# A change to a kernel

A Trainium2 kernel in Tile. Each change is traced through the code before it is run; then its result is given, and at the end why.

## The inputs

From the reference program:

~~~python
kernel_name = 'mk_macaron_d1_jaxref_r4_7f045b'
~~~

The reference program's inputs, by name, type and shape:

~~~text
L0_attn_hidden: float32 [8, 1024, 256]
L0_attn_Wk: float32 [64, 256]
L0_attn_Wv: float32 [64, 256]
L0_attn_Wq: float32 [64, 256]
L0_attn_Wo: float32 [256, 64]
L0_attn_ckw: float32 [64, 4]
L0_attn_ckb: float32 [64]
L0_attn_cvw: float32 [64, 4]
L0_attn_cvb: float32 [64]
L0_attn_cqw: float32 [64, 4]
L0_attn_cqb: float32 [64]
L0_attn_mW1: float32 [64, 64]
L0_attn_mW2: float32 [64, 64]
L0_attn_aW: float32 [64, 256]
L0_attn_ab: float32 [64]
L0_attn_eW: float32 [64, 256]
L0_attn_eb: float32 [64]
L0_attn_tW: float32 [64, 256]
L0_attn_tb: float32 [64]
L0_attn_norm_g: float32 [256]
L0_attn_gW: float32 [256, 256]
L0_attn_gb: float32 [256]
L0_ffn_gate_w: float32 [256, 8]
L0_ffn_w1: float32 [8, 256, 1024]
L0_ffn_w2: float32 [8, 1024, 256]
~~~

## The kernel

This version passes the check below. Parts that the changes do not touch are left out, as marked.

~~~python
import re
from contextlib import ExitStack
from types import SimpleNamespace
import concourse.bass as bass
import concourse.tile as tile
from concourse import mybir
from concourse.masks import make_identity, make_upper_triangular
from concourse._compat import with_exitstack
F32 = mybir.dt.float32
I32 = mybir.dt.int32
AF = mybir.ActivationFunctionType
ALU = mybir.AluOpType
AX = mybir.AxisListType
PSUM = bass.MemoryType.PSUM
DRAM = bass.MemoryType.DRAM
P = 128
B, S, H = 8, 1024, 256
NT = B * S
NI = NT // P
D = 64
NC = S // P
NP = 4
E, F, CAP = 8, 1024, 320
NS = 3
FC = F // P
LN_EPS = 1e-5
EPS = 1e-6
class Shared:
    def __init__(self, ctx, tc, gate_w):
        self.tc, self.nc = tc, tc.nc
        nc = self.nc
        self.engines = {e.engine for e in (nc.tensor, nc.vector, nc.scalar, nc.gpsimd)}
        cp = ctx.enter_context(tc.tile_pool(name="const", bufs=1))
        self.cp = cp
        self.ones = cp.tile([P, P], F32, name="ones")
        nc.gpsimd.memset(self.ones, 1.0)
        self.gw = cp.tile([P, 2, E], F32, name="gw")
        nc.sync.dma_start(self.gw, gate_w.rearrange("(c p) e -> p c e", p=P))
        self.ident = cp.tile([P, P], F32, name="ident")
        make_identity(nc, self.ident)
        self.center(self.gw)
        self.tri = cp.tile([P, P], F32, name="tri")
        make_upper_triangular(nc, self.tri)
        self.ntri = cp.tile([P, P], F32, name="ntri")
        nc.gpsimd.tensor_tensor(self.ntri, self.ones, self.tri, ALU.subtract)
        self.before = cp.tile([P, P], F32, name="before")
        nc.gpsimd.tensor_tensor(self.before, self.tri, self.ident, ALU.subtract)
        nc.gpsimd.memset(self.before[0:D, D:P], 0.0)
        self.nhalf = cp.tile([P, 16], F32, name="nhalf")
        nc.gpsimd.memset(self.nhalf, -0.5)
        self.second = self.Routed(cp, "b", lambda ap: ap.rearrange("p (b c) -> p c b", c=NC))
        self.rank = cp.tile([P, E, 1], F32, name="rank")
        for e in range(E):
            nc.gpsimd.memset(self.rank[:, e, :], float(E - e))
        self.jrow = cp.tile([P, NS * P], F32, name="jrow")
        self.jcol = cp.tile([P, NS], F32, name="jcol")
        exact = dict(allow_small_or_imprecise_dtypes=True)
        nc.gpsimd.iota(self.jrow, pattern=[[1, NS * P]], base=0, channel_multiplier=0, **exact)
        nc.gpsimd.iota(self.jcol, pattern=[[P, NS]], base=0, channel_multiplier=1, **exact)
        nc.gpsimd.tensor_scalar(self.jrow[:, CAP:], self.jrow[:, CAP:], float(-D), None, ALU.add)
        nc.gpsimd.tensor_scalar(self.jcol[D:, 2:3], self.jcol[D:, 2:3], float(-D), None, ALU.add)
        self.rows = cp.tile([P, 2, NS], F32, name="rows")
        nc.gpsimd.memset(self.rows[:, 0, :], 1.0)
        nc.gpsimd.memset(self.rows[:, 0, 2:3], 2.0)
        nc.gpsimd.memset(self.rows[:, 1, :], 0.0)
        nc.gpsimd.memset(self.rows[D:, 1, 2:3], 1.0)
    def idle(self, ps, n):
        for _ in range(n):
            self.nc.tensor.matmul(ps[:, : NS * P], lhsT=self.ident, rhs=self.jrow, start=True, stop=True)
    class Routed:
        def __init__(self, pool, name, by_tile=lambda ap: ap):
            self.dl = pool.tile([P, E, NI], F32, name=f"dl_{name}")
            self.mask = pool.tile([P, E, NI], F32, name=f"mask_{name}")
            self.r16 = pool.tile([P, NI], F32, name=f"r16_{name}")
            self.by_tile = by_tile
# ... lines 76 to 79 left out
    def inv_std(self, t, st, out):
        g, n = self.nc.gpsimd, t.shape[2]
        g.tensor_tensor(t[:, 0], st[:, :, 1], st[:, :, 4], ALU.subtract)
        g.tensor_tensor(t[:, 2], st[:, :, 2], st[:, :, 5], ALU.add)
        g.tensor_tensor(t[:, 0], t[:, 0], t[:, 0], ALU.mult)
        g.tensor_scalar(t[:, 0], t[:, 0], 64.0, H * LN_EPS, ALU.mult, ALU.add)
        g.tensor_tensor(t[:, 0], t[:, 0], t[:, 2], ALU.add)
        g.tensor_tensor(out, t[:, 0], self.nhalf[:, :n], ALU.pow)
    def center(self, gw):
        nc = self.nc
        self.gwc = self.cp.tile([P, 2, 32], F32, name="gwc")
        nc.gpsimd.memset(self.gwc, 0.0)
        off = self.cp.tile([P, 1, E], F32, name="off")
        with self.tc.tile_pool(name="cn_p", bufs=1, space=PSUM) as pp:
            ps = pp.tile([P, E], F32, name="ps")
            for k in range(2):
                nc.tensor.matmul(ps, lhsT=self.ones, rhs=gw[:, k, :], start=(k == 0), stop=(k == 1))
            nc.vector.tensor_scalar(off[:, 0, :], ps, -16.0 / H, None, ALU.mult)
        nc.vector.scalar_tensor_tensor(
            self.gwc[:, :, :E], gw, 16.0, off.to_broadcast([P, 2, E]), ALU.mult, ALU.add
        )
    def choose(self, pool, dl, mask, ranked=None, cut=lambda ap: ap):
        nc = self.nc
        n = dl.shape[2]
        full = [P, E, n]
# ... lines 105 to 109 left out
        nc.vector.tensor_tensor(dl, dl, top[:, 0:1, :].to_broadcast(full), ALU.subtract)
        nc.vector.scalar_tensor_tensor(
            ranked, dl, -(2.0**-25), self.rank.to_broadcast(full), ALU.is_ge, ALU.mult
        )
        nc.vector.tensor_reduce(top[:, 1, :], by_e(ranked), AX.X, ALU.max)
        first = cut(top[:, 1:2, :])
        nc.vector.tensor_tensor(mask, cut(ranked), first.to_broadcast(list(mask.shape)), ALU.is_equal)
class Slots:
    def __init__(self, sh, pool, bank, dr, routed):
        self.sh, self.pool, self.bank, self.dr, self.routed = sh, pool, bank, dr, routed
        self.get = pool.tile([P, E, NS], I32, name="get")
        self.put = pool.tile([P, E, NS], I32, name="put")
        self.dg = pool.tile([P, E // 2, P + 1], F32, name="dg")
        sh.nc.gpsimd.memset(self.dg[:, :, P : P + 1], float(P))
        prev = pool.tile([P, E, NI], F32, name="prev")
        sh.nc.gpsimd.memset(prev[:, :, 0:1], 0.0)
        sh.nc.vector.tensor_copy(prev[:, :, 1:], routed.mask[:, :, : NI - 1])
        flat = lambda m: m.rearrange("p e i -> p (e i)")
        self.mask, self.prev = flat(routed.mask), flat(prev)
    def exps(self):
        dl = self.routed.dl
        self.sh.nc.scalar.activation(dl, dl, AF.Exp)
    def totals(self):
        self.tot = self.pool.tile([P, 2, NI], F32, name="tot")
        self.sh.nc.vector.tensor_reduce(
            self.tot[:, 0], self.routed.dl.rearrange("p e i -> p i e"), AX.X, ALU.add
        )
    def gates(self):
        nc, routed, tot = self.sh.nc, self.routed, self.tot
        nc.vector.reciprocal(tot[:, 0], tot[:, 0])
        nc.vector.tensor_tensor(routed.by_tile(tot[:, 1]), tot[:, 0], routed.r16, ALU.mult)
        self.by_row = tot[:, 1]
    def spread(self):
        nc = self.sh.nc
        t_ps = self.bank("t", "t_ps")
        nc.tensor.transpose(t_ps[:NI, :P], self.by_row, self.sh.ident)
        g = self.pool.tile([NI, P], F32, name="gates")
        nc.scalar.activation(g, t_ps[:NI, :P], AF.Copy, scale=0.5 * 16.0)
        self.gate = self.dr.tile([NT, 1], F32, name="gate_d")
        nc.sync.dma_start(self.gate.rearrange("(i p) o -> i (p o)", p=P), g)
    def begin(self, q, tag, between=lambda n: None):
        nc, sh, pool = self.sh.nc, self.sh, self.pool
        d_ps = self.bank(tag, "d_ps")
        two = slice(q * P, (q + 1) * P)
        nc.tensor.matmul(d_ps[:, :P], lhsT=self.mask[:, two], rhs=sh.tri, start=True, stop=False)
        nc.tensor.matmul(d_ps[:, :P], lhsT=self.prev[:, two], rhs=sh.ntri, start=False, stop=True)
        dg = self.dg[:, q, :]
        nc.scalar.copy(dg[:, :P], d_ps[:, :P])
        between(1)
        b_ps = self.bank(tag, "b_ps")
        nc.tensor.matmul(b_ps[:, 0:1], lhsT=sh.before, rhs=dg[:, P - 1 : P], start=True, stop=True)
        between(1)
# ... lines 162 to 164 left out
    def counts(self, q):
        nc = self.sh.nc
        self.count = [
            self.bank("t", "r_ps")[:, : NS * (P + 1)].rearrange("p (s r) -> p s r", s=NS)
# ... lines 169 to 180 left out
    def tokens(self, e):
        for _ in self.in_two(e):
            pass
    def in_two(self, e):
        nc, sh, pool = self.sh.nc, self.sh, self.pool
        rv = self.count[e % 2]
        tok = pool.tile([P, NS], F32, tag="tok", name="tok", bufs=2)
        upto = pool.tile([P, NS, P], F32, tag="upto", name="upto", bufs=2)
        for a, b in ((0, 1), (1, NS)) if e == 0 else ((0, NS),):
            t, rows = tok[:, a:b], [P, b - a, P]
            nc.vector.tensor_tensor(
                upto[:, a:b], rv[:, a:b, :P], sh.jcol[:, a:b].unsqueeze(2).to_broadcast(rows), ALU.is_le
            )
            nc.vector.tensor_reduce(t, upto[:, a:b], AX.X, ALU.add)
            yield
            nc.vector.scalar_tensor_tensor(t, t, float(-P), rv[:, a:b, P], ALU.add, ALU.add)
            nc.vector.tensor_scalar(self.get[:, e, a:b], t, float(NT - 1), None, ALU.min)
# ... lines 198 to 227 stand in the diff
    with ExitStack() as st:
        rp = st.enter_context(tc.tile_pool(name=f"{name}_r", bufs=1))
        ep = st.enter_context(tc.tile_pool(name=f"{name}_e", bufs=2))
        pp = st.enter_context(tc.tile_pool(name=f"{name}_p", bufs=2, space=PSUM))
        bank = lambda tag, name: pp.tile([P, 512], F32, tag=tag, name=name)
        slots = Slots(sh, rp, bank, dr, routed)
        dst_h = dst.rearrange("n (h d) -> (n h) d", h=2)
        def gather(e):
            xg = ep.tile([P, NS, H], F32, tag="xg", name="xg", bufs=4)
            for s in range(NS):
                nc.gpsimd.indirect_dma_start(
                    out=xg[:, s, :],
                    out_offset=None,
                    in_=src,
                    in_offset=bass.IndirectOffsetOnAxis(ap=slots.get[:, e, s : s + 1], axis=0),
                )
            return xg
        def gate_of(e):
            gate = ep.tile([P, NS], F32, tag="gate", name="gate", bufs=4)
            for s in range(NS):
                nc.gpsimd.indirect_dma_start(
                    out=gate[:, s : s + 1],
                    out_offset=None,
                    in_=slots.gate,
                    in_offset=bass.IndirectOffsetOnAxis(ap=slots.get[:, e, s : s + 1], axis=0),
                )
            return gate
        def center(xg, some=range(NS), xn=None):
            if xn is None:
                xn = ep.tile([P, NS, H], F32, tag="xn", name="xn")
            for s in some:
                ln = ep.tile([P, 8], F32, tag="ln", name="ln", bufs=4)
                nc.vector.bn_stats(ln[:, :6], xg[:, s, :])
# ... lines 261 to 278 stand in the diff
            nc.vector.tensor_tensor(t[:, 3], v[:, 2], t[:, 2], ALU.subtract)
            return t
        def keep(n):
            if n:
# ... lines 283 to 293 stand in the diff
                )
# ... lines 295 to 323 stand in the diff
            def relu(self, f, a=0):
                h = self.hT[:, f, a:]
                nc.scalar.activation(h, h, AF.Relu, scale=-1.0)
        st.enter_context(tc.manual_schedule(engines=sh.engines))
        keep(idle)
        slots.begin(0, "y", keep)
        slots.exps()
        slots.counts(0)
        rows, gates, xn = [], [], {}
# ... lines 333 to 398 stand in the diff
            py = bank("y", "py")
            xh = ep.tile([P, P], F32, tag="xh", name="xh")
            order = [f for f in range(FC) if f != FC - 2] + [FC - 2]
            for f in order:
                for h in range(2):
                    nc.tensor.matmul(
                        py[h * D : (h + 1) * D, :P],
                        lhsT=hT[:, f, 2 * P :],
                        rhs=b[:, f, h * P : (h + 1) * P],
                        start=(f == order[0]),
                        stop=(f == order[-1]),
                        skip_group_check=True,
                    )
            search(e, 0)
            for h in range(2):
                part = slice(h * D, (h + 1) * D)
# ... lines 415 to 420 stand in the diff
                out_offset=bass.IndirectOffsetOnAxis(ap=slots.put[:, e, 2:3], axis=0),
                in_=xh,
                in_offset=None,
# ... lines 424 to 431 stand in the diff
                    nc.tensor.matmul(
                        py[:, :H],
                        lhsT=hT[:, f, s * P : (s + 1) * P],
                        rhs=b[:, f, :],
                        start=(f == 0),
                        stop=(f == FC - 1),
                    )
# ... lines 439 to 446 stand in the diff
                    in_=xo[:, s, :],
                    in_offset=None,
                    bounds_check=NT - 1,
                    oob_is_err=False,
                )
def first_router(sh, rp, pool, src, routed):
    nc, tc = sh.nc, sh.tc
    G, T = 4, 4
    n = G * T
    s_v = src.rearrange("(i p) d -> p i d", p=P)
    with ExitStack() as st:
        pp = st.enter_context(tc.tile_pool(name="fr_p", bufs=4, space=PSUM))
        rows = []
        for i in range(0, NI, n):
            xt = rp.tile([P, n, H], F32, tag="xt", name="xt", bufs=NI // n)
            for g in range(G):
                nc.sync.dma_start(xt[:, g * T : (g + 1) * T, :], s_v[:, i + g * T : i + (g + 1) * T, :])
            rows.append(xt)
        for i in range(0, NI, n):
            xt = rows[i // n]
            for h in range(2):
# ... lines 468 to 470 left out
                for j in range(n // 2):
                    nc.vector.bn_stats(s6[:, j, :], xt[:, h * n // 2 + j, :])
# ... lines 473 to 475 left out
            for g in range(G):
                xT = pool.tile([P, 2, T * P], F32, tag="xT", name="xT", bufs=6)
                for c in range(2):
                    pt = pp.tile([P, T * P], F32, tag="t", name="pt")
                    for t in range(T):
                        nc.tensor.transpose(
                            pt[:, t * P : (t + 1) * P], xt[:, g * T + t, c * P : (c + 1) * P], sh.ident
                        )
                    nc.scalar.copy(xT[:, c, :], pt)
                xTs.append(xT)
            for c in range(2):
                for g in range(G):
# ... lines 488 to 496 left out
            nc.scalar.copy(lt, pl)
            pb = pp.tile([P, T * P], F32, tag="b", name="pb", bufs=2)
            for t in range(T):
                nc.tensor.transpose(pb[:, t * P : (t + 1) * P], lt[:, t * P : (t + 1) * P], sh.ident)
            for g in range(G):
                tiles = slice(i + g * T, i + (g + 1) * T)
                nc.vector.tensor_tensor(
                    routed.dl[:, :, tiles],
                    pb.rearrange("p (t g e) -> p g e t", t=T, g=G)[:, g, :E, :],
                    routed.r16[:, tiles].unsqueeze(1).to_broadcast([P, E, T]),
# ... lines 507 to 510 left out
    return rows
def copied(sh, rows, i, dst):
    n = NI // len(rows)
    d_v = dst.rearrange("(i p) d -> p i d", p=P)
    for g in range(0, n, 4):
        sh.nc.sync.dma_start(d_v[:, i * n + g : i * n + g + 4, :], rows[i][:, g : g + 4, :])
class Memory:
    def __init__(self, ctx, sh, i, x1, x2, out):
        self.sh, self.nc = sh, sh.nc
# ... lines 520 to 523 left out
        self.pool = ctx.enter_context(tc.tile_pool(name="at", bufs=2))
        self.outs = ctx.enter_context(tc.tile_pool(name="at_o", bufs=2))
        self.psum = ctx.enter_context(tc.tile_pool(name="at_p", bufs=2, space=PSUM))
        self.dram = ctx.enter_context(tc.tile_pool(name="at_d", bufs=2, space=DRAM))
# ... lines 528 to 531 left out
        def twice(name, cols, srcs):
            t = cp.tile([P, len(srcs), cols], F32, name=name)
            for r in range(2):
                for n, src in enumerate(srcs):
# ... lines 536 to 541 left out
        nc.sync.dma_start(self.w3[:, :, 3 * D : 4 * D], w_gt[:, :, H:])
        nc.sync.dma_start(self.w3[:, :, 4 * D :], w_in[:, :, 4 * D :])
        self.wg = const("wg", [P, 2, H], w_gt[:, :, 0:H])
        bg = const("bg", [P, 1, H], i["b_gt"][:, 0:H].partition_broadcast(P))
        self.bt = twice("bt", 1, [i["b_gt"][:, H:].rearrange("o d -> d o")])[:, 0, :]
        self.cw = twice("cw", 5, [i["conv"][0:D, 0, :], i["conv"][D:P, 0, :], i["conv"][0:D, 1, :]])
        self.bae = const("bae", [P, 1], i["b_ae"])
        ng = const("ng", [P, 1, H], i["norm_g"].partition_broadcast(P).unsqueeze(1))
        for w, n in ((self.w3, 6 * D), (self.wg, H)):
            ps = self.bank("pre", 2)
            for k in range(2):
                nc.tensor.matmul(ps[:, :n], lhsT=sh.ones, rhs=w[:, k, :], start=(k == 0), stop=(k == 1))
            for k in range(2):
                nc.vector.scalar_tensor_tensor(w[:, k, :], ps[:, :n], -1.0 / H, w[:, k, :], ALU.mult, ALU.add)
        nc.vector.tensor_scalar(self.w3, self.w3, 16.0, None, ALU.mult)
        nc.vector.scalar_tensor_tensor(
            self.wg, self.wg, 16.0, ng.to_broadcast([P, 2, H]), ALU.mult, ALU.mult
        )
        nc.vector.scalar_tensor_tensor(bg, bg, 1.0 / 16.0, ng, ALU.mult, ALU.mult)
        nc.vector.tensor_tensor(self.wg, self.wg, bg.to_broadcast([P, 2, H]), ALU.add)
        self.wo = twice("wo", H, [i["w_o"]])[:, 0, :]
# ... lines 563 to 575 left out
        nc.vector.tensor_copy(self.diag, sh.ident.unsqueeze(1).to_broadcast([P, B, P]))
# ... lines 577 to 579 left out
        st, n2 = self.new_state(), self.new_n2()
        nc.gpsimd.memset(st[:, :, :, 1], 0.0)
        for layer in range(2):
            nc.vector.tensor_copy(st[:, :, layer, 0, :], mw[:, layer : layer + 1, :].to_broadcast([P, NP, D]))
        nc.vector.tensor_copy(n2, mw[:, 2:3, :].to_broadcast([P, NP, D]))
        self.u = [SimpleNamespace(xt={}, kv={}, xr={}, gate={}, xo={}, lo={}, ms={}, rs={}, po={}, lo16={}, xrT={}) for _ in range(NC)]
        self.u[0].st, self.u[0].n2 = st, n2
        self.half = [slice(D * r, D * (r + 1)) for r in range(2)]
    def new_state(self):
        return self.pool.tile([P, NP, 2, 2, D], F32, tag="st", name="st")
    def new_n2(self):
        return self.pool.tile([P, NP, D], F32, tag="n2", name="n2")
    def bank(self, tag, bufs):
        return self.psum.tile([P, 512], F32, tag=tag, name=tag, bufs=bufs)
    def pre(self):
        return self.bank("pre", 2)
    def tail(self):
        return self.bank("tail", 2)
    def one(self):
        return self.bank("core1", 2)
# ... lines 600 to 609 left out
    def inv_std(self, st, n, tag):
        t = self.new(f"{tag}_t", (P, 4, n))
        g = self.nc.gpsimd
        g.tensor_tensor(t[:, 0], st[:, :, 1], st[:, :, 4], ALU.subtract)
        g.tensor_tensor(t[:, 1], st[:, :, 1], st[:, :, 4], ALU.add)
        g.tensor_tensor(t[:, 2], st[:, :, 2], st[:, :, 5], ALU.add)
        g.tensor_tensor(t[:, 0], t[:, 0], t[:, 0], ALU.mult)
        g.tensor_scalar(t[:, 0], t[:, 0], 64.0, H * LN_EPS, ALU.mult, ALU.add)
        g.tensor_tensor(t[:, 0], t[:, 0], t[:, 2], ALU.add)
        g.tensor_tensor(t[:, 3], t[:, 0], self.sh.nhalf[:, :n], ALU.pow)
        return t[:, 3], t[:, 1]
    def load(self, c, u, h):
        u.xt[h] = self.new("xt", (P, NP, H), bufs=3)
        self.nc.scalar.dma_start(u.xt[h], self.x1[c, :, NP * h : NP * (h + 1), :])
    def lx(self, c, u, n):
        self.once(u, "lx", lambda: self.new("lx_st", (P, B, 6)))
        for j in (2 * n, 2 * n + 1):
            self.nc.vector.bn_stats(u.lx[:, j, :], u.xt[j // NP][:, j % NP, :])
    def norm(self, c, u, _):
        u.r16, sums = self.inv_std(u.lx, B, "lx")
        u.nm = self.new("ln_nm", (P, B))
        g = self.nc.gpsimd
        g.tensor_scalar(u.nm, sums, -0.5, None, ALU.mult)
        g.tensor_tensor(u.nm, u.nm, u.r16, ALU.mult)
        g.tensor_scalar(u.nm, u.nm, 1.0 / 16.0, None, ALU.add)
    def xn(self, c, u, n):
        for j in (2 * n, 2 * n + 1):
            x = u.xt[j // NP][:, j % NP, :]
            self.nc.scalar.activation(x, x, AF.Identity, bias=u.nm[:, j : j + 1], scale=u.r16[:, j : j + 1])
    def turn(self, c, u, n):
        h, k = n // 2, n % 2
        self.once(u, "xT", lambda: self.new("xT", (P, 2, B * P)))
        ps = self.pre()
        for j in range(NP):
            self.nc.tensor.transpose(
                ps[:, j * P : (j + 1) * P], u.xt[h][:, j, k * P : (k + 1) * P], self.sh.ident
            )
        yield
        self.nc.scalar.copy(u.xT[:, k, h * 512 : (h + 1) * 512], ps)
    def ae(self, c, u, h):
        self.once(u, "sig", lambda: self.new("sig", (P, 2, 512), bufs=1))
        ps = self.pre()
        for k in range(2):
            self.nc.tensor.matmul(
                ps,
                lhsT=self.w3[:, k, 4 * D : 6 * D],
                rhs=u.xT[:, k, h * 512 : (h + 1) * 512],
# ... lines 657 to 678 left out
    def scan(self, out, m, x, at):
        self.nc.vector.tensor_tensor_scan(out, m, x, at, ALU.mult, ALU.add)
# ... lines 681 to 687 left out
    def spread(self, c, u, _):
        nc, new = self.nc, self.new
        kept = self.dram.tile([B, 5, P], F32, tag="kept", name="kept")
        nc.sync.dma_start(kept, u.few)
        u.a, u.eta = new("a", (P, B, P), bufs=1), new("eta", (P, B, P), bufs=1)
        for t, n in ((u.eta, 4), (u.a, 3)):
            nc.sync.dma_start(t, kept[:, n, :].partition_broadcast(P))
        u.ab, u.last = new("ab", (P, 2, NP, P)), new("last", (P, NP, 1))
        for r in range(2):
            of = kept.rearrange("(p r) n t -> r n p t", r=2)[r]
            for n in range(2):
                nc.sync.dma_start(u.ab[self.half[r], n], of[n].partition_broadcast(D))
            nc.sync.dma_start(u.last[self.half[r]], of[2][:, P - 1 : P].partition_broadcast(D))
# ... lines 701 to 707 left out
    def ends(self, c, u, _):
        u.ends = self.new("ends", (P, 3, B))
        self.nc.gpsimd.memset(u.ends[:, 0], 1.0)
        for n, t in enumerate((u.ct, u.eta)):
            self.nc.gpsimd.tensor_copy(u.ends[:, 1 + n], t[:, :, P - 1])
    def project(self, u, f):
        ps = self.pre()
        for k in range(2):
            for r in range(2):
                self.nc.tensor.matmul(
                    ps[self.half[r], :],
                    lhsT=self.w3[:, k, f * D : (f + 1) * D],
                    rhs=u.xT[:, k].rearrange("h (p r t) -> h p r t", p=NP, r=2)[:, :, r, :],
# ... lines 721 to 733 left out
    def kept(self, c, u, _):
        u.past = self.new("past", (P, 3, NP, 3))
        self.nc.gpsimd.tensor_copy(u.past, u.raws[:, :, :, P:])
    def proj(self, c, u, f):
        ps = self.project(u, f).rearrange("p (b t) -> p b t", b=NP)
        yield
        self.nc.scalar.copy(self.raw(u)[:, f, :, 3:], ps)
# ... lines 741 to 743 left out
    def tap(self, c, u, n):
        f, j = n // 3, n % 3
        self.nc.vector.scalar_tensor_tensor(
            u.kv[f], u.raws[:, f, :, j : j + P], self.cw[:, f, j : j + 1], u.kv[f], ALU.mult, ALU.add
# ... lines 748 to 760 left out
    def thm(self, c, u, _):
# ... lines 762 to 768 left out
        self.nc.scalar.copy(u.th, ps[:, 0:B])
    def rows(self, c, u, f):
# ... lines 771 to 807 left out
    def by_width(self, src, name):
        ps = self.one()
        v = src.rearrange("s (p r) d -> s p (r d)", r=2)
        for p in range(NP):
            self.nc.tensor.transpose(ps[:, p * P : (p + 1) * P], v[:, p], self.sh.ident)
        t = self.new(name, (P, NP, P), bufs=1)
        yield
        self.nc.scalar.copy(t, ps.rearrange("d (p s) -> d p s", p=NP))
        return t
    def zk(self, c, u, _):
        u.ehd = self.new("ehd", (P, 3, B, D), bufs=1)
        u.e, u.hk, u.dz = u.ehd[:, 0], u.ehd[:, 1], u.ehd[:, 2]
        zk = self.by_row(u.kv[0], u.st[:, :, 0, 0, :])
# ... lines 821 to 825 left out
    def ds(self, c, u, _):
        u.ds = self.new("ds", (P, B, D), bufs=1)
        self.nc.vector.scalar_tensor_tensor(u.ds, u.sg, -1.0, u.hk, ALU.add, ALU.mult)
        yield
        self.nc.gpsimd.tensor_tensor(u.ds, u.sg, u.ds, ALU.subtract)
    def pred(self, c, u, _):
        u.hkT = yield from self.by_width(u.hk, "hkT")
        yield
        pred = self.by_row(u.hkT, u.st[:, :, 1, 0, :])
# ... lines 835 to 842 left out
    def sq(self, c, u, n):
# ... lines 844 to 847 left out
        self.nc.vector.tensor_reduce(u.nr[:, n], sq, AX.X, ALU.add)
# ... lines 849 to 851 left out
    def clip(self, c, u, _):
        nc, n1 = self.nc, u.n1
        nc.vector.tensor_tensor(n1[:, 1], u.nr[:, 2], u.kn, ALU.mult)
        nc.vector.tensor_tensor(n1[:, 0], n1[:, 0], n1[:, 1], ALU.add)
# ... lines 856 to 861 left out
        nc.vector.tensor_tensor(u.c3, u.ends, cl.unsqueeze(1).to_broadcast([P, 3, B]), ALU.mult)
    def gc(self, c, u, layer):
        self.once(u, "gc", lambda: self.new("gc", (P, 2, B, 3, D), bufs=1))
        g = (u.dz, u.e)[layer]
        self.nc.vector.tensor_tensor(
            u.gc[:, layer],
            g.unsqueeze(2).to_broadcast([P, B, 3, D]),
            u.c3.rearrange("s n j -> s j n").unsqueeze(3).to_broadcast([P, B, 3, D]),
            ALU.mult,
        )
    def old(self, c, u, n):
        if c + 1 == NC:
            return
        g, st = self.nc.gpsimd, u.st
        at = lambda ap: ap.unsqueeze(3).to_broadcast([P, NP, 2, D])
        self.once(u, "go", lambda: self.new("go", (P, NP, 2, 2, D), bufs=1))
        if n == 0:
            g.tensor_tensor(u.go[:, :, :, 0], st[:, :, :, 0], at(u.ab[:, 0, :, P - 1 : P]), ALU.mult)
        if n == 1:
            g.tensor_tensor(u.go[:, :, :, 1], st[:, :, :, 1], at(u.ab[:, 1, :, P - 1 : P]), ALU.mult)
        if n == 2:
            g.tensor_tensor(u.go[:, :, :, 0], u.go[:, :, :, 0], u.go[:, :, :, 1], ALU.add)
        if n == 3:
            g.tensor_tensor(u.go[:, :, :, 1], st[:, :, :, 1], at(u.last), ALU.mult)
# ... lines 886 to 897 left out
    def state(self, c, u, _):
        if c + 1 == NC:
            return
        st = self.u[c + 1].st = self.new_state()
        flat = lambda ap: ap.rearrange("d p l n o -> d (p l n o)")
        self.nc.vector.tensor_tensor(flat(st), u.ps_w.rearrange("d k x -> d (k x)"), flat(u.go), ALU.add)
    def by_out(self, c, u, _):
# ... lines 905 to 907 left out
        for p in range(NP):
            for r in range(2):
                part = self.half[r]
                self.nc.tensor.matmul(
                    pn[part, p * D : (p + 1) * D],
                    lhsT=nx.st[part, p, 1, 0, :],
                    rhs=self.sh.ident[part, part],
# ... lines 915 to 919 left out
        self.nc.scalar.copy(nx.n2, pn[:, : NP * D].rearrange("d (p o) -> d p o", p=NP))
    def read(self, ps, u, layer, x):
        for n in range(2):
            for p in range(NP):
                for r in range(2):
                    part = self.half[r]
                    self.nc.tensor.matmul(
                        ps[part, p * P : (p + 1) * P],
                        lhsT=u.st[part, p, layer, n, :],
# ... lines 929 to 933 left out
    def read_new(self, ps, u, layer, weights):
        for p in range(NP):
            for r in range(2):
                j = 2 * p + r
                self.nc.tensor.matmul(
                    ps[self.half[r], p * P : (p + 1) * P],
                    lhsT=u.gc[:, layer, j, 0, :],
                    rhs=weights[:, j, :],
# ... lines 942 to 975 left out
    def rts(self, c, u, _):
# ... lines 977 to 979 left out
        self.nc.scalar.copy(u.rts, r)
    def xr(self, c, u, h):
        u.xr[h] = self.new("xr", (P, NP, H))
        self.nc.scalar.dma_start(u.xr[h], self.x1[c, :, NP * h : NP * (h + 1), :])
    def gate(self, c, u, n):
        u.gate[n] = self.new("gate", (P, 2, H), bufs=4)
        ps = self.pre()
        for q in range(2):
            j = 2 * n + q
            for k in range(2):
                self.nc.tensor.matmul(
                    ps[:, q * H : (q + 1) * H],
                    lhsT=u.xT[:, k, j * P : (j + 1) * P],
# ... lines 993 to 997 left out
        self.nc.scalar.copy(u.gate[n], ps.rearrange("p (n d) -> p n d", n=2))
    def wide(self, c, u, h):
        u.po[h] = [self.tail() for r in range(2)]
        for q in range(2):
            for r in range(2):
                part = self.half[r]
                self.nc.tensor.matmul(
                    u.po[h][r][:, q * H : (q + 1) * H], lhsT=u.rts[part, 2 * h + q, :], rhs=self.wo[part], start=True, stop=True
# ... lines 1006 to 1008 left out
        for j in range(NP):
            osq = self.new("osq", (P, H), bufs=1)
            self.nc.scalar.activation(osq, self.out_of(u, h, j), AF.Square, scale=1.0 / 16.0, accum_out=u.ms[h][:, j : j + 1])
    def out_of(self, u, h, j):
        return u.po[h][j % 2][:, j // 2 * H : (j // 2 + 1) * H]
    def rms(self, c, u, h):
        u.rs[h] = self.new("rs", (P, NP))
        self.nc.gpsimd.tensor_scalar(u.ms[h], u.ms[h], EPS, None, ALU.add)
        self.nc.gpsimd.tensor_tensor(u.rs[h], u.ms[h], self.sh.nhalf[:, :NP], ALU.pow)
    def xo(self, c, u, n):
        h, q = n // 2, n % 2
        if h not in u.xo:
            u.xo[h] = self.outs.tile([P, NP, H], F32, tag="xo", name="xo")
# ... lines 1022 to 1025 left out
    def add(self, c, u, n):
        h, two = n // 2, slice(2 * (n % 2), 2 * (n % 2) + 2)
        self.nc.gpsimd.tensor_tensor(u.xo[h][:, two], u.xo[h][:, two], u.xr[h][:, two], ALU.add)
# ... lines 1029 to 1041 left out
    def std(self, c, u, h):
        t = self.new("lo_t", (P, 3, NP))
        u.lo16[h] = self.sh.second.r16[:, c * B + NP * h : c * B + NP * (h + 1)]
        self.sh.inv_std(t, u.lo[h], u.lo16[h])
    def back_turn(self, c, u, n):
# ... lines 1047 to 1050 left out
        for j in range(NP):
            self.nc.tensor.transpose(ps[:, j * P : (j + 1) * P], u.xo[h][:, j, k * P : (k + 1) * P], self.sh.ident)
        yield
        self.nc.scalar.copy(u.xrT[h][:, k, :], ps)
    def logits(self, c, u, h):
# ... lines 1056 to 1068 left out
        self.nc.scalar.copy(lt, ps[:, :P])
        yield
        pb = self.tail()
        self.nc.tensor.transpose(pb[:, :P], lt, self.sh.ident)
        yield
        i = c * B + NP * h
        self.nc.vector.tensor_tensor(
            self.sh.second.dl[:, :, i : i + NP],
            pb[:, :P].rearrange("p (j e) -> p e j", j=NP)[:, :E, :],
            u.lo16[h].unsqueeze(1).to_broadcast([P, E, NP]),
            ALU.mult,
        )
    def choose(self, c, u, last):
        if c + 1 < NC:
            return
        second, n = self.sh.second, c * B
        mask = second.mask.rearrange("p e (b c) -> p e c b", c=NC)
        if last:
            self.sh.choose(self.pool, second.dl[:, :, n:], mask[:, :, c, :])
        else:
            scratch = self.new("xrT", (P, 2, 512), bufs=1).rearrange("p k x -> p (k x)")
            self.sh.choose(
                self.outs,
                second.dl[:, :, :n],
                mask[:, :, :c, :],
                scratch[:, : E * n].rearrange("p (e i) -> p e i", e=E),
# ... lines 1095 to 1105 left out
back_turn2-2 back_turn2-2 spread tap7 back_turn3-2 rts-1 back_turn3-2 rts-1 ds pred std1-2 tap8
logits1-2 rows0 logits1-2 by_out-1 kept lt logits1-2 ksq sq1 logits1-2 choose1-2 thm pred thm wide0-1 back
past+1 xn1+1 ds by_out-1 abq1 back qk wide0-1 ct back mq0 xn2+1 gate0-1 sq1 store0-2
"""
def attention(sh, i, x1, x2, out):
# ... lines 1111 to 1114 left out
    with ExitStack() as st:
        mem = Memory(st, sh, i, x1, x2, out)
        begun = {}
        st.enter_context(tc.manual_schedule(engines=sh.engines))
        for turn in range(-max(offs), NC - min(offs)):
            for name, n, off in order:
                c = turn + off
                if not 0 <= c < NC:
                    continue
                key = name, n, c
                if key in begun:
                    next(begun[key], None)
                    continue
                g = getattr(mem, name)(c, mem.u[c], n)
                if g is not None:
                    begun[key] = g
                    next(g, None)
@with_exitstack
def macaron(ctx, tc, i, out):
    sh = Shared(ctx, tc, i["gate_w"])
# ... lines 1135 to 1157 stand in the diff
    a = {k.split("_", 2)[2]: np.asarray(v) for k, v in inp.items()}
    cat = np.concatenate
    col = lambda x: x.reshape(-1, 1)
    o = {k: a[k] for k in ("hidden", "gate_w", "w1", "w2")}
    o["w_kv_qq_ae"] = cat([a[k].T for k in ("Wk", "Wv", "Wq", "Wq", "aW", "eW")], 1)
    o["w_gt"] = cat([a["gW"].T, a["tW"].T], 1)
    o["b_gt"] = cat([a["gb"], a["tb"]])[None]
    kv = cat([cat([a["ckw"], col(a["ckb"])], 1), cat([a["cvw"], col(a["cvb"])], 1)], 0)
    qq = cat([cat([a["cqw"], col(a["cqb"])], 1)] * 2, 0)
    o["conv"] = np.stack([kv, qq], 1)
    o["b_ae"] = col(cat([a["ab"], a["eb"]]))
# ... lines 1169 to 1171 left out
    return {f"{k}_in": np.ascontiguousarray(v) for k, v in o.items()}
def build(arrays):
    import concourse.bacc as bacc
    nc = bacc.Bacc("TRN2", target_bir_lowering=False, num_devices=1)
    ins = {
        k[: -len("_in")]: nc.dram_tensor(k, v.shape, mybir.dt.from_np(v.dtype), kind="ExternalInput").ap()
        for k, v in arrays.items()
    }
    out = nc.dram_tensor("out", (NT, H), F32, kind="ExternalOutput").ap()
# ... lines 1181 to 1183 left out
def kernel(**inputs):
# ... lines 1185 to 1188 left out
    return r.results[0]["out"].reshape(B, S, H)
~~~

## The check

Each version is built for the chip and then run in the instruction-level simulator with its race detector on. The run must end, and the outputs must be finite and agree with the reference within bounds. A version can fail by a data race, a semaphore race, a deadlock, NaN or inf, wrong values, a read of memory that it has not written, or a refusal by the build. The simulator fills memory that was never written with NaN and refuses most reads of bytes that still belong to an earlier tile. Tile gives a tile its slot at its first write; tiles of one tag take their slots in the order in which the code first writes them, while other ready work may be reordered; a deadlock over slots is found when the kernel is built. The race detector takes semaphore waits and drains, with what follows from them, as order. Queue order serves between TensorE's matmuls and transposes, except in the row-tile case below; on another engine it does not order a compute instruction's write after an earlier compute instruction's read, whatever the distance. It also counts as data races, when nothing orders them, two engines on one PSUM bank and 32-partition quadrant, reads included; two matmuls from different row tiles of one tiling mode into one bank and quadrant; and two Pool instructions in which different Q7 cores both read or both write the same 16 partitions, the cores being counted from each operand's start partition. A wait on an engine's compute instruction covers its earlier compute instructions. Most reads of SBUF or PSUM bytes last written under another tensor's name are refused, padding included.

## Change 1, to the kernel above

~~~diff
--- before.py
+++ after.py
@@ -198,30 +198,38 @@
         nc.vector.tensor_tensor(tok, tok, sh.rows[:, 0, :], ALU.mult)
         nc.vector.tensor_tensor(self.put[:, e, :], tok, sh.rows[:, 1, :], ALU.add)
 class Weights:
-    def __init__(self, nc, pool, w1, w2):
-        self.nc, self.pool, self.w1, self.w2, self.at, self.s = nc, pool, w1, w2, {}, {}
-    def load(self, e):
-        a = self.pool.tile([P, 2, F], F32, tag="w1", name="w1t")
+    def __init__(self, nc, pool, w1, w2, dr, kept, place=None):
+        self.nc, self.pool, self.w1, self.w2, self.dr, self.kept = nc, pool, w1, w2, dr, kept
+        self.a, self.b, self.s = {}, {}, {}
+        self.place = place or (lambda: pool.tile([P, 2, F], F32, tag="s", name="s"))
+    def first(self, e):
+        a = self.pool.tile([P, 2, F], F32, tag="w1", name="w1t", bufs=3)
         self.nc.sync.dma_start(a, self.w1[e].rearrange("(c p) f -> p c f", p=P))
-        b = self.pool.tile([P, FC, H], F32, tag="w2", name="w2t")
+        v = a.rearrange("p c (g i m) -> p c g i m", i=2, m=P)
+        self.a[e] = [[v[:, c, :, i, :] for c in range(2)] for i in range(2)]
+    def second(self, e):
+        b = self.b[e] = self.pool.tile([P, FC, H], F32, tag="w2", name="w2t")
         self.nc.sync.dma_start(b, self.w2[e].rearrange("(c p) d -> p c d", p=P))
-        self.at[e] = a, b
-    def parts(self, e):
-        v = self.at[e][0].rearrange("p c (g i m) -> p c g i m", i=2, m=P)
-        return [[v[:, c, :, i, :] for c in range(2)] for i in range(2)]
-    def sums(self, e, some):
-        (a11, a12), (a21, a22) = self.parts(e)
-        if e not in self.s:
-            self.s[e] = self.pool.tile([P, 4, FC // 2, P], F32, tag="s", name="s")
-        s = self.s[e]
-        for n in some:
-            x, y, op = (
+    def sums(self, e):
+        s = self.s[e] = self.place().rearrange("p a b -> p (a b)")[:, : 2 * F].rearrange(
+            "p (n g m) -> p n g m", n=4, m=P
+        )
+        if e in self.kept:
+            self.nc.sync.dma_start(s, self.kept[e])
+            return
+        (a11, a12), (a21, a22) = self.a[e]
+        for n, (x, y, op) in enumerate(
+            (
                 (a21, a22, ALU.add),
                 (s[:, 0], a11, ALU.subtract),
                 (a11, a21, ALU.subtract),
                 (a12, s[:, 1], ALU.subtract),
-            )[n]
+            )
+        ):
             self.nc.gpsimd.tensor_tensor(s[:, n], x, y, op)
+    def keep(self, e):
+        self.kept[e] = self.dr.tile([P, 4, FC // 2, P], F32, name=f"sums{e}")
+        self.nc.sync.dma_start(self.kept[e], self.s[e])
 def experts(sh, routed, src, dst, weights, dr, name, idle=0):
     nc, tc = sh.nc, sh.tc
     HC = CAP // 2
@@ -261,18 +269,20 @@
                 nc.vector.bn_aggr(ln[:, 6:], ln[:, :6])
                 nc.scalar.activation(xn[:, s, :], xg[:, s, :], AF.Identity, bias=ln[:, 6:7], scale=-1.0)
             return xn
-        def turn(xn, c, xT, between=lambda n: None):
-            pt = bank("t", "pt")
+        def turn(xn, halves, xT, between=lambda n: None):
+            pts = {c: bank("t", "pt") for c in halves}
             for s in range(NS):
                 m = min(P, CAP - s * P)
-                nc.tensor.transpose(
-                    pt[:, s * P : s * P + m], xn[:m, s, c * P : (c + 1) * P], sh.ident[:m, :m]
-                )
+                for c, pt in pts.items():
+                    nc.tensor.transpose(
+                        pt[:, s * P : s * P + m], xn[:m, s, c * P : (c + 1) * P], sh.ident[:m, :m]
+                    )
                 if s < NS - 1:
                     between(1)
-            nc.scalar.copy(xT[:, c, :], pt[:, :CAP])
+            for c, pt in pts.items():
+                nc.scalar.copy(xT[:, c, :], pt[:, :CAP])
         def row_sums(xT):
-            t = ep.tile([P, 4, HC], F32, tag="xs", name="xs")
+            t = ep.tile([P, 4, HC], F32, tag="xs", name="xs", bufs=1)
             v = xT.rearrange("p c (j n) -> p (c j) n", j=2)
             nc.vector.tensor_tensor(t[:, 0:2], v[:, 1:4:2], v[:, 0:2], ALU.subtract)
             nc.vector.tensor_tensor(t[:, 2], v[:, 3], t[:, 0], ALU.subtract)
@@ -283,11 +293,11 @@
                 sh.idle(bank("y", "idle"), n)
         class First:
             def __init__(self, e, xT, t):
-                self.a, self.s = weights.parts(e), weights.s[e]
+                self.a, self.s = weights.a[e], weights.s[e]
                 self.b = xT.rearrange("p c (j n) -> p c j n", j=2)
                 self.t = t
                 self.hT = ep.tile([P, FC, CAP], F32, tag="hT", name="hT")
-                self.x, self.z, self.u = {}, {}, {}
+                self.x, self.z, self.u, self.v = {}, {}, {}, {}
             def product(self, out, a, g, b, start=True, stop=True):
                 nc.tensor.matmul(
                     out, lhsT=a[:, g, :], rhs=b, start=start, stop=stop, skip_group_check=True
@@ -295,29 +305,32 @@
             def one(self, g):
                 x = self.x[g] = bank("x", "x")
                 self.product(x[:, :HC], self.s[:, 1], g, self.t[:, 2])
+                p6 = ep.tile([P, HC], F32, tag="p6", name="p6")
+                nc.scalar.copy(p6, x[:, :HC])
                 self.product(x[:, HC : 2 * HC], self.a[0][0], g, self.b[:, 0, 0], stop=False)
                 u = self.u[g] = ep.tile([P, HC], F32, tag="u", name="u", bufs=3)
-                p6 = ep.tile([P, HC], F32, tag="p6", name="p6")
-                nc.scalar.copy(p6, x[:, :HC])
                 nc.vector.tensor_tensor(u, x[:, HC : 2 * HC], p6, ALU.add)
             def two(self, g):
                 z = self.z[g] = bank("z", "z")
                 self.product(z[:, :HC], self.s[:, 2], g, self.t[:, 1])
+                v = self.v[g] = ep.tile([P, 1, HC], F32, tag="v", name="v")
+                nc.vector.tensor_tensor(v[:, 0], z[:, :HC], self.u[g], ALU.add)
+            def three(self, g):
+                z = self.z[g]
                 self.product(z[:, HC : 2 * HC], self.a[1][1], g, self.t[:, 3])
                 self.product(z[:, 2 * HC : 3 * HC], self.s[:, 0], g, self.t[:, 0], stop=False)
-                v = ep.tile([P, 1, HC], F32, tag="v", name="v")
-                nc.vector.tensor_tensor(v[:, 0], z[:, :HC], self.u[g], ALU.add)
+            def four(self, g):
                 nc.vector.tensor_tensor(
                     self.hT[:, 2 * g + 1, :].rearrange("p (j n) -> p j n", j=2),
-                    z[:, HC : 3 * HC].rearrange("p (j n) -> p j n", j=2),
-                    v.to_broadcast([P, 2, HC]),
+                    self.z[g][:, HC : 3 * HC].rearrange("p (j n) -> p j n", j=2),
+                    self.v[g].to_broadcast([P, 2, HC]),
                     ALU.add,
                 )
-            def three(self, g):
+            def five(self, g):
                 x = self.x[g]
                 self.product(x[:, HC : 2 * HC], self.a[0][1], g, self.b[:, 1, 0], start=False)
                 nc.scalar.activation(self.hT[:, 2 * g, :HC], x[:, HC : 2 * HC], AF.Relu, scale=-1.0)
-            def four(self, g):
+            def six(self, g):
                 z = self.z[g]
                 self.product(z[:, 2 * HC : 3 * HC], self.s[:, 3], g, self.b[:, 1, 1], start=False)
                 nc.vector.tensor_tensor(self.hT[:, 2 * g, HC:], z[:, 2 * HC : 3 * HC], self.u[g], ALU.add)
@@ -333,66 +346,75 @@
         for e in range(2):
             slots.tokens(e)
             rows.append(gather(e))
-        weights.sums(0, range(4))
+        if 0 not in weights.s:
+            weights.sums(0)
         slots.begin(1, "y")
         slots.totals()
+        keep(4)
         slots.counts(1)
         slots.tokens(2)
-        keep(13)
-        third = slots.in_two(3)
+        keep(5)
         xn[0] = center(rows[0], (0,))
         slots.gates()
-        center(rows[0], (1,), xn[0])
-        next(third)
-        center(rows[0], (2,), xn[0])
-        next(third, None)
+        center(rows[0], (1, 2), xn[0])
         rows.append(gather(2))
+        slots.spread()
+        if 0 not in weights.kept:
+            weights.keep(0)
         xT = ep.tile([P, 2, CAP], F32, tag="xT", name="xT")
-        for c in range(2):
-            turn(xn[0], c, xT, keep)
+        turn(xn[0], range(2), xT, keep)
         t = row_sums(xT)
-        slots.spread()
+        slots.tokens(3)
         xn[1] = center(rows[1])
-        gates = [gate_of(0), gate_of(1)]
+        gates = [gate_of(0)]
         searches = {
             (0, 0): lambda: slots.begin(2, "t"),
             (1, 0): lambda: slots.counts(2),
-            (1, 1): lambda: (slots.tokens(4), slots.tokens(5)),
+            (1, 1): lambda: slots.tokens(4),
+            (1, 2): lambda: slots.tokens(5),
             (2, 0): lambda: slots.begin(3, "t"),
             (3, 0): lambda: slots.counts(3),
-            (3, 1): lambda: (slots.tokens(6), slots.tokens(7)),
+            (3, 1): lambda: slots.tokens(6),
+            (3, 2): lambda: slots.tokens(7),
         }
         search = lambda *at: searches.get(at, lambda: None)()
         for e in range(E):
-            xg, b = rows[e], weights.at[e][1]
-            if 0 < e < E - 2:
-                rows.append(gather(e + 2))
-            if 0 < e < E - 1:
+            xg, b = rows[e], weights.b[e]
+            if e + 1 < E:
+                made = e + 1 not in weights.kept
+                if made or e > 0:
+                    weights.sums(e + 1)
+                if made:
+                    weights.keep(e + 1)
+                if e > 0:
+                    weights.second(e + 1)
+                if e + 2 < E:
+                    weights.first(e + 2)
                 gates.append(gate_of(e + 1))
-                weights.load(e + 1)
-            first, hT = First(e, xT, t), None
-            hT = first.hT
-            G = FC // 2
+            first = First(e, xT, t)
+            hT, G = first.hT, FC // 2
             for g in range(G):
                 first.one(g)
                 if g > 0:
-                    first.three(g - 1)
+                    first.five(g - 1)
                 first.two(g)
+                first.three(g)
                 if g > 0:
-                    first.four(g - 1)
+                    first.six(g - 1)
+                first.four(g)
+                if g > 0:
                     first.relu(2 * g - 1)
                     first.relu(2 * g - 2, HC)
             if e + 1 < E:
                 xT = ep.tile([P, 2, CAP], F32, tag="xT", name="xT")
-                turn(xn[e + 1], 0, xT)
-            first.three(G - 1)
+                turn(xn[e + 1], (0,), xT)
+            first.five(G - 1)
             first.relu(2 * G - 1)
             if e + 1 < E:
-                turn(xn[e + 1], 1, xT)
-            first.four(G - 1)
+                turn(xn[e + 1], (1,), xT)
+            first.six(G - 1)
             first.relu(2 * G - 2, HC)
             if e + 1 < E:
-                weights.sums(e + 1, (0, 1))
                 t = row_sums(xT)
             gate = gates[e]
             xo = ep.tile([P, 2, H], F32, tag="xo", name="xo")
@@ -415,6 +437,8 @@
                 nc.vector.scalar_tensor_tensor(
                     xh[part], py[part, :P], gate[part, 2:3], xg[part, 2, h * P : (h + 1) * P], ALU.mult, ALU.add
                 )
+            if e + 2 < E:
+                xn[e + 2] = center(rows[e + 2])
             search(e, 1)
             nc.gpsimd.indirect_dma_start(
                 out=dst_h,
@@ -424,8 +448,8 @@
                 bounds_check=2 * NT - 1,
                 oob_is_err=False,
             )
-            if e + 1 < E:
-                weights.sums(e + 1, (2, 3))
+            if e + 3 < E:
+                rows.append(gather(e + 3))
             for s in range(2):
                 py = bank("y", "py")
                 for f in range(FC):
@@ -439,8 +463,8 @@
                 nc.vector.scalar_tensor_tensor(
                     xo[:, s, :], py[:, :H], gate[:, s : s + 1], xg[:, s, :], ALU.mult, ALU.add
                 )
-                if s == 0 and e + 2 < E:
-                    xn[e + 2] = center(rows[e + 2])
+                if s == 0:
+                    search(e, 2)
                 nc.gpsimd.indirect_dma_start(
                     out=dst,
                     out_offset=bass.IndirectOffsetOnAxis(ap=slots.put[:, e, s : s + 1], axis=0),
@@ -1135,23 +1159,28 @@
     dr = ctx.enter_context(tc.tile_pool(name="dram", bufs=1, space=DRAM))
     x1 = dr.tile([NT, H], F32, name="x1")
     x0 = i["hidden"].rearrange("b s d -> (b s) d")
+    kept = {}
     with ExitStack() as st:
         rp = st.enter_context(tc.tile_pool(name="rows", bufs=1))
-        weights = Weights(tc.nc, st.enter_context(tc.tile_pool(name="f1_w", bufs=2)), i["w1"], i["w2"])
+        place = lambda: rp.tile([P, NI // 4, H], F32, tag="xt", name="s", bufs=4)
+        weights = Weights(tc.nc, st.enter_context(tc.tile_pool(name="f1_w", bufs=2)), i["w1"], i["w2"], dr, kept, place)
         routed = sh.Routed(rp, "a")
         with tc.tile_pool(name="fr", bufs=2) as pool:
             rows = first_router(sh, rp, pool, x0, routed)
         for k in range(2):
-            weights.load(k)
+            weights.first(k)
+            weights.second(k)
             copied(sh, rows, 2 * k, x1)
             copied(sh, rows, 2 * k + 1, x1)
         experts(sh, routed, x0, x1, weights, dr, "f1")
     x2 = dr.tile([NT, H], F32, name="x2")
     attention(sh, i, x1, x2, out)
     with ExitStack() as st:
-        weights = Weights(tc.nc, st.enter_context(tc.tile_pool(name="f2_w", bufs=2)), i["w1"], i["w2"])
-        weights.load(0)
-        weights.load(1)
+        weights = Weights(tc.nc, st.enter_context(tc.tile_pool(name="f2_w", bufs=2)), i["w1"], i["w2"], dr, kept)
+        for k in range(2):
+            weights.sums(k)
+            weights.first(k)
+            weights.second(k)
         experts(sh, sh.second, x2, out, weights, dr, "f2", idle=4)
 def _laid_out(inp):
     import numpy as np
~~~

### Trace

1. Hunks in order.
- `Weights`: `load` splits into `first` (tag "w1", now `bufs=3`) and `second` (tag "w2"). `sums` makes all four sums in a tile from `place()`, or loads them from `kept[e]`. `keep` stores them to the DRAM tile `sums{e}`.
- `turn` takes a list of halves, with one bank "t" each. `xs` gets `bufs=1`.
- `First` reads `weights.a[e]` and gains `self.v`.
- `one` moves the `p6` copy between its two matmuls. `two` splits into `two`, `three`, `four`; the old `three` and `four` become `five` and `six`. Banks "x" and "z" are touched.
- Prologue: conditional `sums(0)`, `keep(4)`, `keep(5)`, earlier `spread`, `weights.keep(0)`, `tokens(3)` whole, one gate, searches split in three.
- Loop head: sums, keep, `second(e + 1)`, `first(e + 2)`, `gate_of(e + 1)`; new product order.
- `center(rows[e + 2])` moves up, `gather(e + 3)` moves behind the scatter to `dst_h`, `search(e, 2)` is added.
- `macaron`: `place` uses tag "xt" of `rp` with `bufs=4`; the second layer loads `sums(0)` and `sums(1)` from DRAM.

2. Written-bits of bank "z". HC = 160, so the regions are A = 0:160, B = 160:320, C = 320:480, all within 512 columns. For group g the TensorE order is A (start), B (start), C (start, `stop=False`), then in `six(g)` C with `start=False`. The Trainium skill, PSUM — Partial Sum Buffer, states that a starting matmul clears the bits of the whole bank and sets those of the columns it writes. C is the last start in its bank, so `six(g)` adds. With two slots, `two(g + 1)` uses the other bank, and `six(g)` is written before `two(g + 2)` takes the slot. For g = 3, the calls between `three(3)` and `six(3)` write banks "t" and "x" only.

3. Bank "x". `one(g)` starts 0:160, then starts 160:320; `five(g)` adds to 160:320. The copy `nc.scalar.copy(p6, x[:, :HC])` now precedes the second matmul, which clears bits and leaves data. Does ScalarE read while TensorE writes the same bank? Both touch one tile, and Tile serializes two engines on one bank of a tile. The same holds for the read of `z[:, :HC]` in `two` ahead of `three`. `five(g - 1)` is written before `one(g + 1)` reuses that slot.

4. Reads against accumulation. `four(g)` must read C before `six(g)` adds to it. Trip g writes `four(g)`, and `six(g)` comes in trip g + 1 or after the loop, the same order as before. `relu(2g - 1)` follows `four(g - 1)`, `relu(2g - 2, HC)` follows `six(g - 1)`. `u` has three slots and `u[g - 1]` is last read in `six(g - 1)` of trip g. `v[g]` is written in `two(g)` and read in `four(g)`. Values are unchanged.

5. Tag "xt" in the first layer. n = 16, so `xt` is `[P, 16, H]` with `bufs=NI // n` = 4; `place` gives `[P, 16, H]` with `bufs=4`, 16 KiB per partition. All four slots hold `rows`, last read by the router and by the `copied` DMAs, all written before `experts`. `sums(0)` is written after them, so a slot frees without a cycle. The view takes 2048 of 4096 floats as `[P, 4, 4, P]`. The four GpSimd operations write all 2048, and `keep` reads only `self.s[e]`, never the stale half. `s[:, 0]` and `s[:, 1]` are written before n = 1 and n = 3 read them, on the same partitions, in SBUF. Sums e + 4 reuses the slot of sums e, long released.

6. First-layer loop indices. Trip 0: `made` is true, so `sums(1)` reads `a[1]`, loaded in `macaron`; `keep(1)`; no `second`; `first(2)`. Trip 1: `sums(2)` reads `a[2]` from trip 0; `second(2)`; `first(3)`. Trip 6: `sums(7)`, `second(7)`, no `first`. Trip 7 loads nothing. At the head of trip e, "w1" holds e, e + 1 and e + 2, which fills three slots; `a[e - 1]` was last read in trip e − 1. "w2" holds `b[e]` and `b[e + 1]`, and `b[e - 1]` was last read at the end of trip e − 1.

7. Second layer. `kept` holds 0 to 7, so `made` is false. `sums(0)` and `sums(1)` fill both "s" slots, trip 0 skips `sums(1)`, and trip 1 loads `sums(2)` into the slot that trip 0 released. The default tile `[P, 2, F]` flattens to exactly 2048 floats. Each load reads a DRAM tile of pool `dr`, which is open for the whole kernel, so Tile sees the write by `keep` and adds the wait. `w1` is the same tensor in both layers, so the sums are valid. The sync queue stalls on `sums(e + 1)` only until trip e − 1 has ended its products.

8. Index tables before their readers. `gate_of(e + 1)` at the head of trip e reads `get[:, e + 1]`, and `gather(e + 3)` in trip e reads `get[:, e + 3]`. Trip 0 needs 3, written by `tokens(3)` in the prologue. Trip 1 needs 4, written by `search(1, 1)` just above the gather. Trip 2 needs 5, from `search(1, 2)`. Trip 3 needs 6, from `search(3, 1)`, and trip 4 needs 7, from `search(3, 2)`. `center(rows[e + 2])` finds its tile from trip e − 1, or the prologue for e = 0. `slots.gate` is written by `spread` before `gate_of(0)`.

9. Slots "xg" and "xn". At `gather(e + 3)` tiles e to e + 3 are live, four of four; tile e − 1 ended in trip e − 1. `xn[e + 2]` takes the slot of `xn[e]`, turned in trip e − 1. `xs` with one slot: `row_sums` is written after `three(3)`, and `six` reads `self.b`, not `t`, so all readers precede the new write.

10. Could bank "t" deadlock? `counts` holds two "t" banks until both `tokens` calls have read them. In the prologue, `counts(1)` gives the banks for experts 2 and 3. `tokens(2)` is written and frees one bank; `tokens(3)` is written only after `t = row_sums(xT)`. `spread` takes the free bank for `t_ps` and releases it after the ScalarE copy. Then `pts = {c: bank("t", "pt") for c in halves}` needs two banks: c = 0 gets the free one, and c = 1 needs the bank of `count[1]`.

11. That bank is released by `tokens(3)`, whose `is_le` and `scalar_tensor_tensor` run on VectorE. Under `tc.manual_schedule(engines=sh.engines)` they are written behind `row_sums(xT)` on VectorE. `row_sums` reads `v[:, 3]`, part of `xT[:, 1, :]`, written by the copy from the c = 1 bank. The cycle is: transpose c = 1 needs the slot, the slot needs `tokens(3)`, `tokens(3)` stands behind `row_sums`, and `row_sums` needs the transpose. The removed lines `next(third)` and `next(third, None)` finished expert 3 before any `turn`. The rest of `counts`, lines 169 to 180, is left out; the printed lines show tag "t" and `rv = self.count[e % 2]`. If `manual_schedule` keeps written order on each engine, the cycle is certain. `tokens(3)` has no data dependence on `row_sums`, so a scheduler that lets ready work pass a blocked instruction would break it.

12. The same test in the loop: `counts(2)` at (1, 0), `tokens(4)` and `tokens(5)` in trip 1, and the next "t" request is `turn` in trip 2. Trip 3 has the same shape, so no cycle forms there.

13. Space. "w1" grows by 8 KiB. The first layer drops "s" from its pool, 16 KiB, and `xs` drops 2560 bytes. The second layer has no `rows` pool. PSUM stays at tags t, y, x, z with two banks each, eight in all.

14. Weighing. Values, written-bits, indices and space close in steps 2 to 9, 12 and 13. The one open fault is the slot cycle on tag "t" in step 11, which a build that keeps the written VectorE order meets in the first prologue. The forecast is a deadlock found at build; a pass follows only if `tokens(3)` may overtake `row_sums`.

Verdict before the run: it deadlocks (chance of passing: 22 in 100).

### Result

The version deadlocked.

~~~text
DeadlockException: Deadlock detected!
Tile pt_785 (needed by I-787, InstMatmult from kernel.py::277) is waiting for a slot of tag 't' of pool 'f1_p' (bufs=2); all of that tag's slots are held by pt_784, r_ps_729.
Tile w2t_1036 (needed by I-1037, InstDMACopy from kernel.py::212) is waiting for a slot of tag 'w2' of pool 'f1_w' (bufs=2); all of that tag's slots are held by w2t_607, w2t_619.
Tile w1t_1038 (needed by I-1039, InstDMACopy from kernel.py::207) is waiting for a slot of tag 'w1' of pool 'f1_w' (bufs=3); all of that tag's slots are held by w1t_605, w1t_617, w1t_840.
If the tiles on a line above must be live at the same time, raise bufs= for their tag or give some of them another tag.
  line 1216, in kernel: nc = build(arrays)
  line 1210, in build: with tile.TileContext(nc) as tc:
~~~

## Trying a fix

Step 11 found this cycle: `r_ps_729` is `count[1]`, `pt_784` the bank for c = 0, and `pt_785` the one for c = 1. The fix writes `tokens(3)` before `turn`. The "w1" and "w2" waits belong to later trips and follow from the stall.

~~~diff
--- before.py
+++ after.py
@@ -363,7 +363,7 @@
             weights.keep(0)
         xT = ep.tile([P, 2, CAP], F32, tag="xT", name="xT")
+        slots.tokens(3)
         turn(xn[0], range(2), xT, keep)
         t = row_sums(xT)
-        slots.tokens(3)
         xn[1] = center(rows[1])
         gates = [gate_of(0)]
~~~

VectorE now reads `count[1]` before it meets `row_sums`, so both "t" banks come free for the two `pt` tiles: one from `tokens(3)`, one from the ScalarE copy of `t_ps`. No tile or space is added, and `get[:, 3]` is still written before `gather(3)`. The "w1" and "w2" slots free when trip 0 ends. The remaining risk is a race or a second cycle that the build never reached, likely around the sums kept in DRAM. Chance of passing: 82 in 100.

The patched version passed the check.

The pass confirms that writing `tokens(3)` before `turn` cures the cycle and that the "w1" and "w2" waits came from it; the patched version was not run on a chip. The patch moves only `tokens(3)`, which reads `self.count[e % 2]`, so the pass also bears out that `r_ps_729` is `count[1]`; the rest of `counts` is left out. The patch gives up the late place of `tokens(3)`: the second `pt` transposes and `row_sums` now wait for it. Step 12 shows no other place to mend.

## Why change 1 failed

Tiles of one tag live at the same time must not outnumber its `bufs`, and under `manual_schedule` the reader that has to free the slot for a new tile must not stand, on its engine, behind work that needs the new tile. The slot rule comes from the message, the order from the code. Before the change, `next(third)` and `next(third, None)` finished expert 3 before any `turn`, which took one bank per call.

On a chip. The build stops while the instructions are being ordered, so no program exists and nothing reaches a chip.

The trace in hindsight. Steps 10 and 11 decided it, and they hold. The doubt in steps 11 and 14, whether `tokens(3)` may overtake `row_sums`, is settled for this build: it did not, and the patched version passed once it was written first. Steps 10 to 12 rested partly on the left-out lines of `counts`, and step 11 on a stated assumption about `manual_schedule`. The last sentence of step 2 is false: in trip 3, `six(2)` is written after `three(3)` and writes a bank of tag "z". It does no harm, since it is the other bank of that tag and `six` passes `start=False`. The trace named no second fault, and the run of the patched version showed none.

To carry over. When a change under `manual_schedule` moves the last use of a tile later or makes more tiles of one tag live at once, count the live tiles of that tag against `bufs` at each allocation. Then check whether the releasing use is written, on its engine, behind an instruction that needs the new tile, directly or through other instructions.
